# A change to a kernel

A Trainium2 kernel in raw Bass. Each change is traced through the code before it is run; then its result is given, and at the end why.

## The inputs

The reference program's inputs, by name, type and shape:

~~~text
x: float32 [8, 256, 128]
ctx_1024: float32 [8, 256, 128]
g_xattn: float32 [1]
g_ffn: float32 [1]
L0_xattn_Wq: float32 [128, 128]
L0_xattn_bq: float32 [128]
L0_xattn_Wk: float32 [128, 128]
L0_xattn_bk: float32 [128]
L0_xattn_Wv: float32 [128, 128]
L0_xattn_bv: float32 [128]
L0_xattn_Er: float32 [256, 8]
L0_ffn_gate_w: float32 [15, 128]
L0_ffn_fc1_w: float32 [15, 256, 128]
L0_ffn_fc1_b: float32 [15, 256]
L0_ffn_geglu_mult: float32 [15, 128]
L0_ffn_fc2_w: float32 [15, 128, 128]
L0_ffn_fc2_b: float32 [15, 128]
L0_ffn_s_fc1_w: float32 [512, 128]
L0_ffn_s_fc1_b: float32 [512]
L0_ffn_s_geglu_mult: float32 [256]
L0_ffn_s_fc2_w: float32 [128, 256]
L0_ffn_s_fc2_b: float32 [128]
~~~

## The kernel

This version passes the check below. Parts that the changes do not touch are left out, as marked.

~~~python
from contextlib import ExitStack
import concourse.bass as bass
from concourse import mybir
F32 = mybir.dt.float32
BF16 = mybir.dt.bfloat16
F16 = mybir.dt.float16
ALU = mybir.AluOpType
ACT = mybir.ActivationFunctionType
AX = mybir.AxisListType
B, S, D = 8, 256, 128
H, DH = 16, 8
QB = 16
HG = 128 // QB
G = H // HG
NB = S // QB
J = S // (2 * QB)
TT = S // 128
E, TOPK = 15, 3
EX = E + 2
EC = E + 1
PAIRS = B // 2
LEAD = 2
PT_ = 2 * S
UW = S - 1 + 2 * QB
PADS = 8 - TOPK
PAD_VALUE = 2.0
EPS = 1e-5
TOP_EPS = 1e-20
MASKED = -1e30
ATTENTION = [
    "S00", "ln1a", "W0", "S01", "W1", "S02", "W2", "W3", "S03", "ln1b", "W4", "S04", "W5", "tr1", "S05",
    "VW", "NW", "S06", "q", "S07", "k", "ln2b", "S10", "U0", "tr2", "S11", "U1", "v", "S12", "gate", "U2", "U3",
    "S13", "heads", "U4", "route", "S14", "U5", "S15", "V0", "N0", "mask", "S16", "comb", "S17",
]
UNITS = [(0, 0, 0, 1), (0, 0, 4, 3), (1, 0, 8, 5), (2, 1, 8, 5), (1, 0, 12, 7), (2, 1, 12, 7)]
SLOTS = [(0, 0, 0), (1, 1, 0), (2, 1, 1)]
def flamingo_block(nc, x, ctxT, g_xattn, g_ffn, wqT, bq, wkT, bk, wvT, bv, erw, gateT,
                   w1T, b1x, b1g, mult, w2T, b2, identity, identity16, head_mask, query_mask, causal, onehot, out):
    with ExitStack() as ctx:
        def sb(name, shape, dt=F32):
            return ctx.enter_context(nc.sbuf_tensor(name, shape, dt))
        def sem(name):
            return ctx.enter_context(nc.semaphore(name))
# ... lines 44 to 51 left out
        id_s, id16_s = sb("id_s", [128, 128]), sb("id16_s", [128, 128], F16)
        hm_s, qm_s = sb("hm_s", [128, 128], F16), sb("qm_s", [128, QB], F16)
        causal_f, causal_s = sb("causal_f", [2 * QB, 2, 128]), sb("causal_s", [2 * QB, 2, 128], BF16)
        oh_s = sb("oh_s", [3 * EC, E, 128], F16)
        g_s, tanh_s = sb("g_s", [128, 2]), sb("tanh_s", [128, 2])
# ... lines 57 to 65 left out
        q_s = sb("q_s", [128, 2, G, S], F16)
        k_h, k_l = sb("k_h", [128, 2, G, S], F16), sb("k_l", [64, 2, G, S], F16)
        q_over_heads = sb("q_over_heads", [128, 2, G, NB, 128], F16)
        q_spread_s = sb("q_spread_s", [128, 4 * HG, S], F16)
        q_over_queries = sb("q_over_queries", [128, 2, G, 2, NB, 128], F16)
        v_f, v_s = sb("v_f", [128, S]), sb("v_s", [128, 2, TT, H, 2 * DH + 1], F16)
        negmax = sb("negmax", [128, G, J, 2])
        p_f = sb("p_f", [128, 4, 2, S])
        p_s = sb("p_s", [128, G, 2 * J, 2, S], F16)
# ... lines 75 to 80 left out
        comb, comb_r, comb3 = (sb("comb", [128, TT, EC]), sb("comb_r", [128, TT, EC]),
                               sb("comb3", [128, TT, 3 * EC], F16))
# ... lines 83 to 88 left out
        q_dram = nc.dram_tensor("q_scratch", (2, G * 128, S), F16, kind="Internal").ap()
        sc = [ctx.enter_context(nc.psum_tensor(f"sc{i}", [128, 512], F32)) for i in range(4)]
        tp = [ctx.enter_context(nc.psum_tensor(f"tp{i}", [128, 512], F32)) for i in range(2)]
        acc = ctx.enter_context(nc.psum_tensor("acc", [128, 512], F32))
        misc = ctx.enter_context(nc.psum_tensor("misc", [128, 512], F32))
# ... lines 94 to 98 left out
        q_spread = [sem(f"q_spread{p}") for p in range(2)]
# ... lines 100 to 105 left out
        q_done, q_high, q_ready, k_done, k_high, k_ready, v_done, v_ready = (
            sem("q_done"), sem("q_high"), sem("q_ready"), sem("k_done"), sem("k_high"), sem("k_ready"),
            sem("v_done"), sem("v_ready"))
        heads_ready, queries_ready = sem("heads_ready"), sem("queries_ready")
        scores_done, max_ready, exp_ready, high_ready, low_ready = (
            sem("scores_done"), sem("max_ready"), sem("exp_ready"), sem("high_ready"), sem("low_ready"))
# ... lines 112 to 114 left out
        var2_ready, rstd2_ready, xn2_ready = sem("var2_ready"), sem("rstd2_ready"), sem("xn2_ready")
        tr2_done, x2_high, x2_ready, gate_done, logits_ready, probs_ready = (
            sem("tr2_done"), sem("x2_high"), sem("x2_ready"), sem("gate_done"), sem("logits_ready"),
            sem("probs_ready"))
        comb_ready, combT_done, combT_ready = sem("comb_ready"), sem("combT_done"), sem("combT_ready")
# ... lines 120 to 123 left out
        N_ATTN, N_MOE = 12, 8
        x_view = x.rearrange("b (t p) d -> p b t d", p=128)
        out_view = out.rearrange("b (t p) d -> p b t d", p=128)
        def unit(step):
            return step[0] == "W", int(step[0] == "W"), int(step[1])
        def copy_pt(eng, copy, b, g, u):
            eng.wait_ge(pt_done, len(UNITS) * (G * b + g) + u + 1)
            slot, _, blk, _ = UNITS[u]
            q0 = blk % 8 * QB
            dst = pt_s[:, slot, :, :, q0:q0 + 4 * QB].rearrange("p c h (k i) -> p (c h) k i", k=4)
            src = tp[u % 2][:, :].bitcast(F16).rearrange("p (k m i) -> p m k i", k=4, i=QB)
            copy(dst, src).then_inc(pt_ready[u % 2], 1)
        @block.sync
        def _(sp):
            def load_ctx(at, p):
                sp.dma_start(c_s[:, p, :], ctxT[:, bass.ds(at, S)]).then_inc(ctx_loaded[p], 16)
            def load_x(first, end, loaded):
                sp.dma_start(x_s[:, first:end, :].rearrange("p b (t d) -> p b t d", t=TT),
                             x_view[:, first:end]).then_inc(loaded, 16)
            def spread_q(b, p, k):
                sp.wait_ge(q_ready, b + 1)
                sp.wait_ge(queries_ready, b + 1)
                sp.dma_start(q_dram[p].rearrange("(g p) s -> p g s", g=G), q_s[:, p, :, :]).then_inc(q_stored[p], 16)
                sp.wait_ge(q_stored[p], 16 * (k + 1))
                src = q_dram[p].rearrange("(n d) s -> d n s", d=DH)
                for i in range(QB):
                    sp.dma_start(q_spread_s[i * DH:(i + 1) * DH, :, :], src).then_inc(q_spread[p], 16)
            sp.sem_inc(out_free, 1)
            load_x(0, 1, x0_loaded)
            sp.dma_start(id_s[:, :], identity).then_inc(attn_loaded, 16)
            sp.dma_start(wq_s[:, :, :], wqT).then_inc(attn_loaded, 16)
            sp.dma_start(bq_s[:, :], bq).then_inc(attn_loaded, 16)
            sp.dma_start(wk_s[:, :, :], wkT).then_inc(attn_loaded, 16)
            load_ctx(0, 0)
            for dst, src in ((bk_s, bk), (wv_s, wvT), (hm_s, head_mask), (qm_s, query_mask), (erw_s, erw),
                             (id16_s, identity16)):
                sp.dma_start(dst[:, :], src).then_inc(attn_loaded, 16)
            sp.dma_start(causal_f[:, :, :], causal).then_inc(attn_loaded, 16)
            sp.dma_start(bv_s[:, :], bv.partition_broadcast(128)).then_inc(attn_loaded, 16)
            load_ctx(S, 1)
            spread_q(0, 0, 0)
            load_x(1, B, x_loaded)
            for dst, src in ((gate_s, gateT), (b1x_s, b1x), (b1g_s, b1g), (mult_s, mult), (b2_s, b2)):
                sp.dma_start(dst[:, :], src).then_inc(moe_loaded, 16)
            for dst, src in ((w1_stage, w1T), (w2_s, w2T), (oh_s, onehot)):
                sp.dma_start(dst[:, :, :], src).then_inc(moe_loaded, 16)
            spread_q(1, 1, 0)
            with sp.Fori(0, PAIRS - 1) as i:
                even, odd, pair = sp.snap((2 * i + 2) * S), sp.snap((2 * i + 3) * S), sp.snap(2 * i)
                sp.wait_ge(v_ready, 2 * i + 1)
                load_ctx(even, 0)
                spread_q(2 * i + 2, 0, i + 1)
                sp.wait_ge(v_ready, 2 * i + 2)
                load_ctx(odd, 1)
                spread_q(2 * i + 3, 1, i + 1)
                sp.wait_ge(out_ready, i + 2)
                sp.dma_start(out_view[:, bass.ds(pair, 2)],
                             out_s.rearrange("p (b t d) -> p b t d", b=2, t=TT)).then_inc(out_stored, 16)
                sp.wait_ge(out_stored, 16 * (i + 1))
                sp.sem_inc(out_free, 1)
            sp.wait_ge(out_ready, PAIRS + 1)
            sp.dma_start(out_view[:, B - 2:B],
                         out_s.rearrange("p (b t d) -> p b t d", b=2, t=TT)).then_inc(out_stored, 16)
            sp.wait_ge(out_stored, 16 * PAIRS)
        @block.gpsimd
        def _(pool):
            nc.gpsimd.memset(half_s[:, :], -0.5).then_inc(half_ready, 1)
            pool.wait_ge(half_ready, 1)
            def rsqrt(v, r, ready_in, ready_out, b):
                pool.wait_ge(ready_in, b + 1)
                nc.gpsimd.tensor_tensor(r[:, :], v[:, :], half_s[:, :], ALU.pow).then_inc(ready_out, 1)
            def attention(b, front, tail):
                for step in ATTENTION:
                    if front and step == "ln1a":
                        rsqrt(var, rstd, var1_ready, rstd1_ready, b + 1)
                    if tail and step == "NW":
                        rsqrt(var2, rstd2, var2_ready, rstd2_ready, b - 1)
                    if step[0] == "S":
                        g, j = int(step[1]), int(step[2])
                        L = 2 * QB * (j + 1)
                        pool.wait_ge(high_ready, G * J * b + J * g + j + 1)
                        nc.gpsimd.tensor_tensor(p_s[:, g, 2 * j:2 * j + 2, 1, 0:L], p_f[:, j % 4, :, 0:L],
                                                p_s[:, g, 2 * j:2 * j + 2, 0, 0:L], ALU.subtract)\
                            .then_inc(low_ready, 1)
            rsqrt(var, rstd, var1_ready, rstd1_ready, 0)
            attention(0, True, False)
            with pool.Fori(0, PAIRS - 1) as i:
                attention(2 * i + 1, True, True)
                attention(2 * i + 2, True, True)
            attention(B - 1, False, True)
            rsqrt(var2, rstd2, var2_ready, rstd2_ready, B - 1)
        @block.scalar
        def _(act):
            act.dma_start(g_s[:, 0:1], g_xattn.partition_broadcast(128)).then_inc(gains_loaded, 16)
            act.dma_start(g_s[:, 1:2], g_ffn.partition_broadcast(128)).then_inc(gains_loaded, 16)
            act.wait_ge(gains_loaded, 32)
            nc.scalar.activation(tanh_s[:, :], g_s[:, :], ACT.Tanh).then_inc(gains_ready, 1)
            act.sem_inc(combT_ready, 1)
            act.sem_inc(yT_ready, 1)
            act.wait_ge(attn_loaded, 16 * N_ATTN)
            act.wait_ge(consts_ready, 1)
            def front_work(step, b, p):
                if step == "tr1":
                    act.wait_ge(tr1_done, b + 1)
                    nc.scalar.copy(xnT[:, :], misc[:, 0:S]).then_inc(xnT_ready, 1)
                if step in "qk":
                    done, dst, bias, high = ((q_done, q_s, bq_s, q_high) if step == "q" else
                                             (k_done, k_h, bk_s, k_high))
                    act.wait_ge(done, b + 1)
                    for g in range(G):
                        ins = nc.scalar.activation(dst[:, p, g, :], misc[:, g * S:(g + 1) * S], ACT.Identity,
                                                   bias=bias[:, g:g + 1])
                    ins.then_inc(high, 1)
            def tail_work(step, b, p):
                if step == "tr2":
                    act.wait_ge(tr2_done, b + 1)
                    nc.scalar.copy(x2_h[:, p * S:(p + 1) * S], misc[:, 0:S]).then_inc(x2_high, 1)
                if step == "route":
                    act.wait_ge(logits_ready, b + 1)
                    nc.scalar.activation(prob[:, :, :], logit[:, :, :], ACT.Exp).then_inc(probs_ready, 1)
                if step == "comb":
                    act.wait_ge(combT_done, b + 1)
                    nc.scalar.copy(comb3T[:, p * S:(p + 1) * S], misc[0:3 * EC, 0:S // 2].bitcast(F16))
                    nc.scalar.copy(combT[:, p * S:(p + 1) * S], misc[0:EC, S:2 * S]).then_inc(combT_ready, 1)
            def attention(b, p, front, tail):
                for step in ATTENTION:
                    if front:
                        front_work(step, b + 1, 1 - p)
                    if tail:
                        tail_work(step, b - 1, 1 - p)
                    if step[0] == "S":
                        g, j = int(step[1]), int(step[2])
                        n = G * J * b + J * g + j
                        act.wait_ge(max_ready, n + 1)
                        if not (isinstance(b, int) and n < 4):
                            act.wait_ge(low_ready, n - 3)
                        L = 2 * QB * (j + 1)
                        for c in range(2):
                            ins = nc.scalar.activation(p_f[:, j % 4, c, 0:L], sc[j % 4][:, c * S:c * S + L],
                                                       ACT.Exp, bias=negmax[:, g, j, c:c + 1])
                        ins.then_inc(exp_ready, 1)
                        act.wait_ge(exp_ready, n + 1)
                        nc.scalar.copy(p_s[:, g, 2 * j:2 * j + 2, 0, 0:L], p_f[:, j % 4, :, 0:L])\
                            .then_inc(high_ready, 1)
                    if step[0] in "UW" and int(step[1]) % 2 == 0:
                        before, g, u = unit(step)
                        if tail or not before:
                            copy_pt(act, nc.scalar.copy, b - before, g, u)
            def experts(i):
                for e in range(EX):
                    act.wait_ge(gate_half_done, EX * i + e + 1)
                    nc.scalar.activation(gelu_s[:, e % 2, :], sc[2 * (e % 2) + 1][:, :], ACT.Gelu,
                                         bias=b1g_s[:, e:e + 1]).then_inc(gelu_ready, 1)
                act.wait_ge(y_done, i + 1)
                nc.scalar.activation(yT, acc[:, :], ACT.Identity, scale=tanh_s[:, 1:2]).then_inc(yT_ready, 1)
            for step in ("tr1", "q", "k"):
                front_work(step, 0, 0)
            attention(0, 0, True, False)
            act.wait_ge(moe_loaded, 16 * N_MOE)
            act.wait_ge(w1_split, 1)
            with act.Fori(0, PAIRS - 1) as i:
                attention(2 * i + 1, 1, True, True)
                attention(2 * i + 2, 0, True, True)
                experts(i)
            attention(B - 1, 1, False, True)
            for u in (0, 2, 4):
                copy_pt(act, nc.scalar.copy, B - 1, 1, u)
            for step in ("tr2", "route", "comb"):
                tail_work(step, B - 1, 1)
            experts(PAIRS - 1)
        @block.vector
        def _(dve):
            def own(ins):
                dve.drain()
            dve.sem_inc(act_ready, 1)
            dve.sem_inc(out_ready, 1)
            dve.sem_inc(queries_ready, 1)
            def stats_of(b, st, m, v, ready):
                for t in range(TT):
                    ins = nc.vector.bn_stats(st[:, t, :], x_s[:, bass.ds(b, 1), t * 128:(t + 1) * 128])
                own(ins)
                for t in range(TT):
                    ins = nc.vector.bn_aggr(m[:, t, :], st[:, t, :])
                own(ins)
                nc.vector.tensor_scalar(v[:, :], m[:, :, 1], EPS, None, ALU.add).then_inc(ready, 1)
            def normalise(b, m, r, dst, ready):
                for t in range(TT):
                    ins = nc.vector.tensor_scalar(dst[:, t * 128:(t + 1) * 128],
                                                  x_s[:, bass.ds(b, 1), t * 128:(t + 1) * 128],
                                                  m[:, t, 0:1], r[:, t:t + 1], ALU.subtract, ALU.mult)
                ins.then_inc(ready, 1)
            def low_part(dst, src, bias, high, rows, p, ready):
                for g in range(G):
                    ins = nc.vector.scalar_tensor_tensor(out=dst[rows, p, g, :], in0=src[rows, g * S:(g + 1) * S],
                                                         scalar=bias[rows, g:g + 1], in1=high[rows, p, g, :],
                                                         op0=ALU.add, op1=ALU.subtract)
                ins.then_inc(ready, 1)
            def front_work(step, b, p, k):
                if step == "ln1a":
                    dve.wait_ge(x0_loaded if isinstance(b, int) and b == 0 else x_loaded, 16)
                    stats_of(b, stats, mv, var, var1_ready)
                if step == "ln1b":
                    dve.wait_ge(rstd1_ready, b + 1)
                    normalise(b, mv, rstd, xn, xn1_ready)
                if step == "q":
                    dve.wait_ge(q_high, b + 1)
                    low_part(q_s, misc, bq_s, q_s, slice(64, 128), p, q_ready)
                if step == "k":
                    dve.wait_ge(k_high, b + 1)
                    low_part(k_l, misc, bk_s, k_h, slice(0, 64), p, k_ready)
                if step == "heads":
                    for g in range(G):
                        ins = nc.vector.tensor_tensor(
                            q_over_heads[:, p, g, :, :].rearrange("p k (h i) -> p k h i", h=HG),
                            q_s[:, p, g, :].rearrange("p (k i) -> p k i", i=QB).unsqueeze(2)
                            .broadcast_to((128, NB, HG, QB)),
                            hm_s[:, :].rearrange("p (h i) -> p h i", h=HG).unsqueeze(1)
                            .broadcast_to((128, NB, HG, QB)), ALU.mult)
                    ins.then_inc(heads_ready, 1)
                if step == "mask":
                    dve.wait_ge(q_spread[p], 16 * QB * (k + 1))
                    for n in range(2 * G):
                        ins = nc.vector.tensor_tensor(
                            q_over_queries[:, p, n // 2, n % 2, :, :].rearrange("p k (h i) -> p k h i", h=HG),
                            q_spread_s[:, HG * n:HG * (n + 1), :].rearrange("p h (k i) -> p k h i", i=QB),
                            qm_s[:, :].unsqueeze(1).unsqueeze(1).broadcast_to((128, NB, HG, QB)), ALU.mult)
                    ins.then_inc(queries_ready, 1)
                if step == "v":
                    dve.wait_ge(v_done, b + 1)
                    own(nc.vector.tensor_tensor(v_f[:, :].rearrange("p (t f) -> p t f", t=TT),
                                                misc[:, 0:S].rearrange("p (t f) -> p t f", t=TT),
                                                bv_s[:, :].unsqueeze(1).broadcast_to((128, TT, D)), ALU.add))
                    vf = v_f[:, :].rearrange("p (n d) -> p n d", d=DH)
                    vs = v_s[:, p, :, :, :].rearrange("p t h d -> p (t h) d")
                    own(nc.vector.tensor_copy(vs[:, :, 0:DH], vf))
                    nc.vector.tensor_tensor(vs[:, :, DH:2 * DH], vf, vs[:, :, 0:DH], ALU.subtract)\
                        .then_inc(v_ready, 1)
            def tail_work(step, b, p):
                if step == "ln2b":
                    dve.wait_ge(rstd2_ready, b + 1)
                    normalise(b, mv2, rstd2, xn2, xn2_ready)
                if step == "tr2":
                    dve.wait_ge(x2_high, b + 1)
                    cols = slice(p * S, (p + 1) * S)
                    nc.vector.tensor_tensor(x2_l[:, cols], misc[:, 0:S], x2_h[:, cols],
                                            ALU.subtract).then_inc(x2_ready, 1)
                if step == "gate":
                    dve.wait_ge(gate_done, b + 1)
                    lg = misc[:, 0:TT * EC].rearrange("p (t e) -> p t e", t=TT)[:, :, 0:E]
                    own(nc.vector.tensor_reduce(ngate[:, :], lg, AX.X, ALU.max, negate=True))
                    nc.vector.tensor_tensor(logit[:, :, :], lg, ngate[:, :].unsqueeze(2).broadcast_to((128, TT, E)),
                                            ALU.add).then_inc(logits_ready, 1)
                if step == "route":
                    dve.wait_ge(probs_ready, b + 1)
                    own(nc.vector.tensor_reduce(psum_[:, :], prob[:, :, :], AX.X, ALU.add))
                    own(nc.vector.reciprocal(ngate[:, :], psum_[:, :]))
                    own(nc.vector.tensor_tensor(padded[:, :, 0:E], prob[:, :, :],
                                                ngate[:, :].unsqueeze(2).broadcast_to((128, TT, E)), ALU.mult))
                    for t in range(TT):
                        ins = nc.vector.max(top[:, t, :], padded[:, t, :])
                    own(ins)
                    for t in range(TT):
                        ins = nc.vector.match_replace(rest[:, t, :], top[:, t, :], padded[:, t, :], 0.0)
                    own(ins)
                    nc.vector.tensor_tensor(comb[:, :, 0:E], padded[:, :, 0:E], rest[:, :, 0:E], ALU.subtract)
                    own(nc.vector.tensor_reduce(psum_[:, :], top[:, :, PADS:8], AX.X, ALU.add))
                    own(nc.vector.tensor_scalar(psum_[:, :], psum_[:, :], TOP_EPS, None, ALU.add))
                    own(nc.vector.reciprocal(ngate[:, :], psum_[:, :]))
                    own(nc.vector.tensor_tensor(comb[:, :, 0:E], comb[:, :, 0:E],
                                                ngate[:, :].unsqueeze(2).broadcast_to((128, TT, E)), ALU.mult))
                    own(nc.vector.tensor_copy(comb3[:, :, 0:EC], comb[:, :, :]))
                    own(nc.vector.tensor_tensor(comb_r[:, :, :], comb[:, :, :], comb3[:, :, 0:EC], ALU.subtract))
                    own(nc.vector.tensor_copy(comb3[:, :, EC:2 * EC], comb_r[:, :, :]))
                    nc.vector.tensor_tensor(comb3[:, :, 2 * EC:], comb_r[:, :, :], comb3[:, :, EC:2 * EC],
                                            ALU.subtract).then_inc(comb_ready, 1)
            def normalise_heads(b, g):
                dve.wait_ge(pv_done, G * b + g + 1)
                pv = acc[:, 0:TT * HG * (2 * DH + 1)].rearrange("p (n d) -> p n d", d=2 * DH + 1)
                nc.vector.reciprocal(rden[:, :], pv[:, :, 2 * DH])
                own(nc.vector.tensor_reduce(pv_s[:, :, :],
                                            pv[:, :, 0:2 * DH].rearrange("p n (c d) -> p n d c", c=2), AX.X,
                                            ALU.add))
                nc.vector.tensor_tensor(attn[:, :, HG * g:HG * (g + 1), :],
                                        pv_s[:, :, :].rearrange("p (t h) d -> p t h d", t=TT),
                                        rden[:, :].rearrange("p (t h) -> p t h", t=TT).unsqueeze(3)
                                        .broadcast_to((128, TT, HG, DH)), ALU.mult).then_inc(pv_read, 1)
                if g == G - 1:
                    dve.drain()
                    xb = x_s[:, bass.ds(b, 1), :]
                    own(nc.vector.scalar_tensor_tensor(
                        out=xb, in0=attn[:, :, :, :].rearrange("p t h d -> p (t h d)").unsqueeze(1),
                        scalar=tanh_s[:, 0:1], in1=xb, op0=ALU.mult, op1=ALU.add))
                    stats_of(b, stats2, mv2, var2, var2_ready)
            def attention(b, p, k, front, tail):
                for step in ATTENTION:
                    if front:
                        front_work(step, b + 1, 1 - p, k + p)
                    if tail:
                        tail_work(step, b - 1, 1 - p)
                    if step[0] == "S":
                        g, j = int(step[1]), int(step[2])
                        dve.wait_ge(scores_done, G * J * b + J * g + j + 1)
                        pair = sc[j % 4][:, :].rearrange("p (c t) -> p c t", c=2)[:, :, 0:2 * QB * (j + 1)]
                        nc.vector.tensor_reduce(negmax[:, g, j, :], pair, AX.X, ALU.max,
                                                negate=True).then_inc(max_ready, 1)
                    if step[0] in "UW" and int(step[1]) % 2 == 1:
                        before, g, u = unit(step)
                        if tail or not before:
                            copy_pt(dve, nc.vector.tensor_copy, b - before, g, u)
                    if step == "N0":
                        normalise_heads(b, 0)
                    if step == "NW" and tail:
                        normalise_heads(b - 1, 1)
            def experts(i):
                for e in range(EX):
                    dve.wait_ge(gelu_ready, EX * i + e + 1)
                    dve.wait_ge(up_half_done, EX * i + e + 1)
                    dst = act1 if e < E else act2
                    ins = nc.vector.scalar_tensor_tensor(out=dst[:, e % 2, :], in0=sc[2 * (e % 2)][:, :],
                                                         scalar=b1x_s[:, e:e + 1], in1=gelu_s[:, e % 2, :],
                                                         op0=ALU.add, op1=ALU.mult)
                    if e < E:
                        own(ins)
                        ins = nc.vector.tensor_tensor(act2[:, e % 2, :], act1[:, e % 2, :], tp[e % 2][:, :],
                                                      ALU.mult)
                    ins.then_inc(act_ready, 1)
                dve.wait_ge(yback_done, i + 1)
                xp = x_s[:, bass.ds(2 * i, 2), :]
                nc.vector.tensor_tensor(out_s.rearrange("p (b f) -> p b f", b=2),
                                        misc[:, :].rearrange("p (b f) -> p b f", b=2), xp,
                                        ALU.add).then_inc(out_ready, 1)
            front_work("ln1a", 0, 0, 0)
            nc.vector.memset(v_s[:, :, :, :, 2 * DH:], 1.0)
            nc.vector.memset(padded[:, :, E:], PAD_VALUE)
            nc.vector.memset(comb[:, :, E:], 1.0)
            nc.vector.memset(p_s[:, :, :, :, :].bitcast(F32), 0.0)
            front_work("ln1b", 0, 0, 0)
            dve.wait_ge(attn_loaded, 16 * N_ATTN)
            nc.vector.tensor_scalar(wq_s[:, :, :], wq_s[:, :, :], DH ** -0.5, None, ALU.mult)
            nc.vector.tensor_scalar(bq_s[:, :], bq_s[:, :], DH ** -0.5, None, ALU.mult)
            nc.vector.tensor_copy(causal_s[:, :, :], causal_f[:, :, :])
            own(nc.vector.tensor_copy(erw_h[:, :], erw_s[:, :]))
            nc.vector.tensor_tensor(erw_l[:, :], erw_s[:, :], erw_h[:, :], ALU.subtract).then_inc(consts_ready, 1)
            for step in ("q", "k", "v", "heads", "mask"):
                front_work(step, 0, 0, 0)
            dve.wait_ge(gains_ready, 1)
            attention(0, 0, 0, True, False)
            dve.wait_ge(moe_loaded, 16 * N_MOE)
            nc.vector.tensor_copy(gate_h[:, :], gate_s[:, :])
            own(nc.vector.tensor_copy(w1_h[:, :, :], w1_stage))
            nc.vector.tensor_tensor(gate_l[:, :], gate_s[:, :], gate_h[:, :], ALU.subtract)
            nc.vector.tensor_tensor(w1_l[:, :, :], w1_stage, w1_h[:, :, :], ALU.subtract).then_inc(w1_split, 1)
            nc.vector.tensor_tensor(w2_s[:, :, :], w2_s[:, :, :],
                                    mult_s[:, :].unsqueeze(2).broadcast_to((128, EX, D)),
                                    ALU.mult).then_inc(w2_scaled, 1)
            with dve.Fori(0, PAIRS - 1) as i:
                attention(2 * i + 1, 1, i, True, True)
                attention(2 * i + 2, 0, i + 1, True, True)
                dve.wait_ge(out_free, i + 1)
                experts(i)
            attention(B - 1, 1, PAIRS - 1, False, True)
            for u in (1, 3, 5):
                copy_pt(dve, nc.vector.tensor_copy, B - 1, 1, u)
            normalise_heads(B - 1, 1)
            for step in ("ln2b", "tr2", "gate", "route"):
                tail_work(step, B - 1, 1)
            dve.wait_ge(out_free, PAIRS)
            experts(PAIRS - 1)
        @block.tensor
        def _(pe):
            mm = nc.tensor.matmul
            def three(out_, stat_h, stat_l, mov_h, mov_l, start=True, stop=True):
                mm(out_, stat_h, mov_h, start=start, stop=False)
                mm(out_, stat_h, mov_l, start=False, stop=False)
                return mm(out_, stat_l, mov_h, start=False, stop=stop)
            def front_work(step, b, p, k):
                if step == "tr1":
                    pe.wait_ge(xn1_ready, b + 1)
                    for t in range(TT):
                        ins = nc.tensor.transpose(misc[:, t * 128:(t + 1) * 128], xn[:, t * 128:(t + 1) * 128],
                                                  id_s[:, :])
                    ins.then_inc(tr1_done, 1)
                if step == "q":
                    pe.wait_ge(xnT_ready, b + 1)
                    for g in range(G):
                        ins = mm(misc[:, g * S:(g + 1) * S], wq_s[:, g, :], xnT[:, :], start=True, stop=True)
                    ins.then_inc(q_done, 1)
                if step == "k":
                    pe.wait_ge(q_ready, b + 1)
                    pe.wait_ge(ctx_loaded[p], 16 * (k + 1))
                    for g in range(G):
                        ins = mm(misc[:, g * S:(g + 1) * S], wk_s[:, g, :], c_s[:, p, :], start=True, stop=True)
                    ins.then_inc(k_done, 1)
                if step == "v":
                    pe.wait_ge(k_ready, b + 1)
                    for t in range(TT):
                        ins = mm(misc[:, t * 128:(t + 1) * 128], c_s[:, p, t * 128:(t + 1) * 128], wv_s[:, :],
                                 start=True, stop=True)
                    ins.then_inc(v_done, 1)
            def tail_work(step, b, p):
                if step == "tr2":
                    pe.wait_ge(xn2_ready, b + 1)
                    for t in range(TT):
                        ins = nc.tensor.transpose(misc[:, t * 128:(t + 1) * 128], xn2[:, t * 128:(t + 1) * 128],
                                                  id_s[:, :])
                    ins.then_inc(tr2_done, 1)
                if step == "gate":
                    pe.wait_ge(x2_ready, b + 1)
                    for t in range(TT):
                        cols = slice(p * S + t * 128, p * S + (t + 1) * 128)
                        ins = three(misc[:, t * EC:t * EC + E], x2_h[:, cols], x2_l[:, cols], gate_h[:, :],
                                    gate_l[:, :])
                    ins.then_inc(gate_done, 1)
                if step == "comb":
                    pe.wait_ge(comb_ready, b + 1)
                    for t in range(TT):
                        nc.tensor.transpose(misc[0:EC, S + t * 128:S + (t + 1) * 128], comb[:, t, :], id_s[:, :])
                    for t in range(TT):
                        ins = nc.tensor.transpose(misc[0:3 * EC, t * 64:(t + 1) * 64].bitcast(F16),
                                                  comb3[:, t, :], id16_s[:, :])
                    ins.then_inc(combT_done, 1)
            def scores(p, g, j):
                bank = sc[j % 4]
                L = 2 * QB * (j + 1)
                for c in range(2):
# ... lines 549 to 556 left out
                    ins = mm(bank[:, c * S + L - 2 * QB:c * S + L], causal_s[:, c, :], id16_s[0:2 * QB, 0:2 * QB],
                             start=False, stop=True)
                ins.then_inc(scores_done, 1)
            def transposes(b, g, u):
                slot, kt, blk, last = UNITS[u]
                pe.wait_ge(low_ready, G * J * b + J * g + last + 1)
                if not (isinstance(b, int) and b == 0 and g == 0 and u < 2):
                    pe.wait_ge(pt_ready[u % 2], 3 * (G * b + g) + u // 2)
                for n in range(4):
                    for c in range(2):
                        at = 64 * (2 * n + c)
                        ins = nc.tensor.transpose(tp[u % 2][:, at:at + 64].bitcast(F16),
                                                  p_s[:, g, blk + n, c, kt * 128:(kt + 1) * 128], id16_s[:, :])
                ins.then_inc(pt_done, 1)
# ... lines 571 to 583 left out
            def next_scores(b, p, n, after_experts=None):
                g, j = n // J, n % J
                if n == 0:
                    pe.wait_ge(heads_ready, b + 1)
                    pe.wait_ge(queries_ready, b + 2)
                    pe.wait_ge(k_ready, b + 1)
                    if after_experts is not None:
                        pe.wait_ge(act_ready, EX * after_experts + 1)
                if not (isinstance(b, int) and G * J * b + n < 4):
                    pe.wait_ge(exp_ready, G * J * b + n - 3)
                scores(p, g, j)
            def attention(b, p, k, front, tail, after_experts=None, ahead=False, next_ahead=False):
                if not ahead:
                    for n in range(LEAD):
                        next_scores(b, p, n, after_experts)
                for step in ATTENTION:
                    if step == ("tr1" if front else "tr2"):
                        pe.wait_ge(v_ready, b + 1)
                        if tail:
                            pe.wait_ge(combT_ready, b)
                        if after_experts is not None:
                            pe.wait_ge(out_ready, after_experts + 1)
                    if tail and front and step == "tr2":
                        pe.wait_ge(k_ready, b + 2)
                    if tail and front and step == "v":
                        pe.wait_ge(x2_ready, b)
                    if tail and front and step == "gate":
                        pe.wait_ge(v_ready, b + 2)
                    if tail and step == "comb":
                        pe.wait_ge(logits_ready, b)
                    if tail:
                        tail_work(step, b - 1, 1 - p)
                    if front:
                        front_work(step, b + 1, 1 - p, k + p)
                    if step[0] == "S":
                        n = J * int(step[1]) + int(step[2]) + LEAD
                        if n < G * J:
                            next_scores(b, p, n)
                        elif next_ahead:
                            next_scores(b + 1, 1 - p, n - G * J)
                    if step[0] in "UW":
                        before, g, u = unit(step)
                        if tail or not before:
                            transposes(b - before, g, u)
                    if step == "V0":
                        values(b, p, 0)
                    if step == "VW" and tail:
                        values(b - 1, 1 - p, 1, after_experts)
            def experts(i, b_last, groups):
                def up(e):
                    gate_bank, up_bank = sc[2 * (e % 2) + 1], sc[2 * (e % 2)]
                    if e >= 2:
                        pe.wait_ge(act_ready, EX * i + e)
                    three(gate_bank[:, :], w1_h[:, e, 128:256], w1_l[:, e, 128:256], x2_h[:, :], x2_l[:, :])\
                        .then_inc(gate_half_done, 1)
                    if e < E:
                        mm(tp[e % 2][:, :], oh_s[:, e, :], comb3T[:, :], start=True, stop=True)
                    three(up_bank[:, :], w1_h[:, e, 0:128], w1_l[:, e, 0:128], x2_h[:, :], x2_l[:, :])\
                        .then_inc(up_half_done, 1)
                def down(e):
                    pe.wait_ge(act_ready, EX * i + e + 2)
                    mm(acc[:, :], w2_s[:, e, :], act2[:, e % 2, :], start=(e == 0), stop=False)
                pe.wait_ge(combT_ready, 2 * i + 3)
                pe.wait_ge(exp_ready, G * J * (b_last + 1))
                for s in pt_ready:
                    pe.wait_ge(s, 3 * groups)
                pe.wait_ge(pv_read, groups)
                for e in range(EX):
                    up(e)
                    if e >= 1:
                        down(e - 1)
                down(EX - 1)
                mm(acc[:, :], b2_s[:, :], combT[:, :], start=False, stop=True).then_inc(y_done, 1)
                pe.wait_ge(yT_ready, i + 2)
                for n in range(2 * TT):
                    ins = nc.tensor.transpose(misc[:, n * 128:(n + 1) * 128], yT[:, n * 128:(n + 1) * 128], id_s[:, :])
                ins.then_inc(yback_done, 1)
# ... lines 661 to 682 left out
_ARGS = ["x", "ctxT", "g_xattn", "g_ffn", "wqT", "bq", "wkT", "bk", "wvT", "bv", "erw", "gateT", "w1T", "b1x",
         "b1g", "mult", "w2T", "b2", "identity", "identity16", "head_mask", "query_mask", "causal", "onehot"]
def kernel(**inputs):
# ... lines 686 to 703 left out
    mult = np.concatenate([a["L0_ffn_geglu_mult"], sm.reshape(2, 128)])
# ... lines 705 to 728 left out
    args = [nc.dram_tensor(f"in_{k}", arrays[f"in_{k}"].shape, mybir.dt.from_np(arrays[f"in_{k}"].dtype), kind="ExternalInput").ap() for k in _ARGS]
    out = nc.dram_tensor("out", (B, S, D), F32, kind="ExternalOutput").ap()
# ... lines 731 to 733 left out
~~~

## The check

Each version is built for the chip and then run in the instruction-level simulator with its race detector on. The run must end, and the outputs must be finite and agree with the reference within bounds. A version can fail by a data race, a semaphore race, a deadlock, NaN or inf, wrong values, a read of memory that it has not written, or a refusal by the build. The simulator fills memory that was never written with NaN and refuses most reads of bytes that still belong to an earlier tile.

## Change 1, to the kernel above

~~~diff
--- before.py
+++ after.py
@@ -19,7 +19,7 @@
 EX = E + 2
 EC = E + 1
 PAIRS = B // 2
-LEAD = 2
+LEAD = 3
 PT_ = 2 * S
 UW = S - 1 + 2 * QB
 PADS = 8 - TOPK
@@ -28,9 +28,10 @@
 TOP_EPS = 1e-20
 MASKED = -1e30
 ATTENTION = [
-    "S00", "ln1a", "W0", "S01", "W1", "S02", "W2", "W3", "S03", "ln1b", "W4", "S04", "W5", "tr1", "S05",
-    "VW", "NW", "S06", "q", "S07", "k", "ln2b", "S10", "U0", "tr2", "S11", "U1", "v", "S12", "gate", "U2", "U3",
-    "S13", "heads", "U4", "route", "S14", "U5", "S15", "V0", "N0", "mask", "S16", "comb", "S17",
+    "S00", "ln1a", "W0", "S01", "W1", "ln1b", "S02", "W2", "W3", "tr1", "S03", "W4", "S04", "q", "W5",
+    "S05", "ql", "VW", "NW", "S06", "k", "heads", "S07", "kl", "U0", "ln2b", "S10", "v", "U1", "tr2",
+    "S11", "mask0", "x2l", "S12", "U2", "U3", "gate", "mask1", "S13", "U4", "route", "mask2", "S14", "U5", "mask3",
+    "S15", "V0", "N0", "S16", "comb", "S17",
 ]
 UNITS = [(0, 0, 0, 1), (0, 0, 4, 3), (1, 0, 8, 5), (2, 1, 8, 5), (1, 0, 12, 7), (2, 1, 12, 7)]
 SLOTS = [(0, 0, 0), (1, 1, 0), (2, 1, 1)]
@@ -133,6 +134,15 @@
             dst = pt_s[:, slot, :, :, q0:q0 + 4 * QB].rearrange("p c h (k i) -> p (c h) k i", k=4)
             src = tp[u % 2][:, :].bitcast(F16).rearrange("p (k m i) -> p m k i", k=4, i=QB)
             copy(dst, src).then_inc(pt_ready[u % 2], 1)
+        def mask(eng, ops, b, p, k, n):
+            if n == 0:
+                eng.wait_ge(q_spread[p], 16 * QB * (k + 1))
+            ins = ops.tensor_tensor(
+                q_over_queries[:, p, n // 2, n % 2, :, :].rearrange("p k (h i) -> p k h i", h=HG),
+                q_spread_s[:, HG * n:HG * (n + 1), :].rearrange("p h (k i) -> p k h i", i=QB),
+                qm_s[:, :].unsqueeze(1).unsqueeze(1).broadcast_to((128, NB, HG, QB)), ALU.mult)
+            if n == 2 * G - 1:
+                ins.then_inc(queries_ready, 1)
         @block.sync
         def _(sp):
             def load_ctx(at, p):
@@ -187,17 +197,20 @@
             sp.wait_ge(out_stored, 16 * PAIRS)
         @block.gpsimd
         def _(pool):
+            pool.sem_inc(queries_ready, 1)
             nc.gpsimd.memset(half_s[:, :], -0.5).then_inc(half_ready, 1)
             pool.wait_ge(half_ready, 1)
             def rsqrt(v, r, ready_in, ready_out, b):
                 pool.wait_ge(ready_in, b + 1)
                 nc.gpsimd.tensor_tensor(r[:, :], v[:, :], half_s[:, :], ALU.pow).then_inc(ready_out, 1)
-            def attention(b, front, tail):
+            def attention(b, p, k, front, tail):
                 for step in ATTENTION:
                     if front and step == "ln1a":
                         rsqrt(var, rstd, var1_ready, rstd1_ready, b + 1)
                     if tail and step == "NW":
                         rsqrt(var2, rstd2, var2_ready, rstd2_ready, b - 1)
+                    if front and step[:4] == "mask":
+                        mask(pool, nc.gpsimd, b + 1, 1 - p, k + p, int(step[4]))
                     if step[0] == "S":
                         g, j = int(step[1]), int(step[2])
                         L = 2 * QB * (j + 1)
@@ -206,11 +219,11 @@
                                                 p_s[:, g, 2 * j:2 * j + 2, 0, 0:L], ALU.subtract)\
                             .then_inc(low_ready, 1)
             rsqrt(var, rstd, var1_ready, rstd1_ready, 0)
-            attention(0, True, False)
+            attention(0, 0, 0, True, False)
             with pool.Fori(0, PAIRS - 1) as i:
-                attention(2 * i + 1, True, True)
-                attention(2 * i + 2, True, True)
-            attention(B - 1, False, True)
+                attention(2 * i + 1, 1, i, True, True)
+                attention(2 * i + 2, 0, i + 1, True, True)
+            attention(B - 1, 1, PAIRS - 1, False, True)
             rsqrt(var2, rstd2, var2_ready, rstd2_ready, B - 1)
         @block.scalar
         def _(act):
@@ -226,7 +239,7 @@
                 if step == "tr1":
                     act.wait_ge(tr1_done, b + 1)
                     nc.scalar.copy(xnT[:, :], misc[:, 0:S]).then_inc(xnT_ready, 1)
-                if step in "qk":
+                if step in ("q", "k"):
                     done, dst, bias, high = ((q_done, q_s, bq_s, q_high) if step == "q" else
                                              (k_done, k_h, bk_s, k_high))
                     act.wait_ge(done, b + 1)
@@ -245,6 +258,11 @@
                     act.wait_ge(combT_done, b + 1)
                     nc.scalar.copy(comb3T[:, p * S:(p + 1) * S], misc[0:3 * EC, 0:S // 2].bitcast(F16))
                     nc.scalar.copy(combT[:, p * S:(p + 1) * S], misc[0:EC, S:2 * S]).then_inc(combT_ready, 1)
+            def high_part(b, n):
+                g, j = n // J, n % J
+                L = 2 * QB * (j + 1)
+                act.wait_ge(exp_ready, G * J * b + n + 1)
+                nc.scalar.copy(p_s[:, g, 2 * j:2 * j + 2, 0, 0:L], p_f[:, j % 4, :, 0:L]).then_inc(high_ready, 1)
             def attention(b, p, front, tail):
                 for step in ATTENTION:
                     if front:
@@ -262,9 +280,10 @@
                             ins = nc.scalar.activation(p_f[:, j % 4, c, 0:L], sc[j % 4][:, c * S:c * S + L],
                                                        ACT.Exp, bias=negmax[:, g, j, c:c + 1])
                         ins.then_inc(exp_ready, 1)
-                        act.wait_ge(exp_ready, n + 1)
-                        nc.scalar.copy(p_s[:, g, 2 * j:2 * j + 2, 0, 0:L], p_f[:, j % 4, :, 0:L])\
-                            .then_inc(high_ready, 1)
+                        if g or j:
+                            high_part(b, J * g + j - 1)
+                        if g == G - 1 and j == J - 1:
+                            high_part(b, G * J - 1)
                     if step[0] in "UW" and int(step[1]) % 2 == 0:
                         before, g, u = unit(step)
                         if tail or not before:
@@ -297,7 +316,6 @@
                 dve.drain()
             dve.sem_inc(act_ready, 1)
             dve.sem_inc(out_ready, 1)
-            dve.sem_inc(queries_ready, 1)
             def stats_of(b, st, m, v, ready):
                 for t in range(TT):
                     ins = nc.vector.bn_stats(st[:, t, :], x_s[:, bass.ds(b, 1), t * 128:(t + 1) * 128])
@@ -325,13 +343,14 @@
                 if step == "ln1b":
                     dve.wait_ge(rstd1_ready, b + 1)
                     normalise(b, mv, rstd, xn, xn1_ready)
-                if step == "q":
+                if step == "ql":
                     dve.wait_ge(q_high, b + 1)
                     low_part(q_s, misc, bq_s, q_s, slice(64, 128), p, q_ready)
-                if step == "k":
+                if step == "kl":
                     dve.wait_ge(k_high, b + 1)
                     low_part(k_l, misc, bk_s, k_h, slice(0, 64), p, k_ready)
                 if step == "heads":
+                    dve.wait_ge(q_ready, b + 1)
                     for g in range(G):
                         ins = nc.vector.tensor_tensor(
                             q_over_heads[:, p, g, :, :].rearrange("p k (h i) -> p k h i", h=HG),
@@ -340,14 +359,6 @@
                             hm_s[:, :].rearrange("p (h i) -> p h i", h=HG).unsqueeze(1)
                             .broadcast_to((128, NB, HG, QB)), ALU.mult)
                     ins.then_inc(heads_ready, 1)
-                if step == "mask":
-                    dve.wait_ge(q_spread[p], 16 * QB * (k + 1))
-                    for n in range(2 * G):
-                        ins = nc.vector.tensor_tensor(
-                            q_over_queries[:, p, n // 2, n % 2, :, :].rearrange("p k (h i) -> p k h i", h=HG),
-                            q_spread_s[:, HG * n:HG * (n + 1), :].rearrange("p h (k i) -> p k h i", i=QB),
-                            qm_s[:, :].unsqueeze(1).unsqueeze(1).broadcast_to((128, NB, HG, QB)), ALU.mult)
-                    ins.then_inc(queries_ready, 1)
                 if step == "v":
                     dve.wait_ge(v_done, b + 1)
                     own(nc.vector.tensor_tensor(v_f[:, :].rearrange("p (t f) -> p t f", t=TT),
@@ -362,7 +373,7 @@
                 if step == "ln2b":
                     dve.wait_ge(rstd2_ready, b + 1)
                     normalise(b, mv2, rstd2, xn2, xn2_ready)
-                if step == "tr2":
+                if step == "x2l":
                     dve.wait_ge(x2_high, b + 1)
                     cols = slice(p * S, (p + 1) * S)
                     nc.vector.tensor_tensor(x2_l[:, cols], misc[:, 0:S], x2_h[:, cols],
@@ -414,18 +425,26 @@
                         out=xb, in0=attn[:, :, :, :].rearrange("p t h d -> p (t h d)").unsqueeze(1),
                         scalar=tanh_s[:, 0:1], in1=xb, op0=ALU.mult, op1=ALU.add))
                     stats_of(b, stats2, mv2, var2, var2_ready)
-            def attention(b, p, k, front, tail):
+            def maximum(b, n):
+                g, j = n // J, n % J
+                dve.wait_ge(scores_done, G * J * b + n + 1)
+                pair = sc[j % 4][:, :].rearrange("p (c t) -> p c t", c=2)[:, :, 0:2 * QB * (j + 1)]
+                nc.vector.tensor_reduce(negmax[:, g, j, :], pair, AX.X, ALU.max,
+                                        negate=True).then_inc(max_ready, 1)
+            def attention(b, p, k, front, tail, ahead=False, next_ahead=False):
+                if not ahead:
+                    maximum(b, 0)
                 for step in ATTENTION:
                     if front:
                         front_work(step, b + 1, 1 - p, k + p)
                     if tail:
                         tail_work(step, b - 1, 1 - p)
                     if step[0] == "S":
-                        g, j = int(step[1]), int(step[2])
-                        dve.wait_ge(scores_done, G * J * b + J * g + j + 1)
-                        pair = sc[j % 4][:, :].rearrange("p (c t) -> p c t", c=2)[:, :, 0:2 * QB * (j + 1)]
-                        nc.vector.tensor_reduce(negmax[:, g, j, :], pair, AX.X, ALU.max,
-                                                negate=True).then_inc(max_ready, 1)
+                        n = J * int(step[1]) + int(step[2]) + 1
+                        if n < G * J:
+                            maximum(b, n)
+                        elif next_ahead:
+                            maximum(b + 1, 0)
                     if step[0] in "UW" and int(step[1]) % 2 == 1:
                         before, g, u = unit(step)
                         if tail or not before:
@@ -464,8 +483,10 @@
             nc.vector.tensor_copy(causal_s[:, :, :], causal_f[:, :, :])
             own(nc.vector.tensor_copy(erw_h[:, :], erw_s[:, :]))
             nc.vector.tensor_tensor(erw_l[:, :], erw_s[:, :], erw_h[:, :], ALU.subtract).then_inc(consts_ready, 1)
-            for step in ("q", "k", "v", "heads", "mask"):
+            for step in ("ql", "kl", "v", "heads"):
                 front_work(step, 0, 0, 0)
+            for n in range(2 * G):
+                mask(dve, nc.vector, 0, 0, 0, n)
             dve.wait_ge(gains_ready, 1)
             attention(0, 0, 0, True, False)
             dve.wait_ge(moe_loaded, 16 * N_MOE)
@@ -477,15 +498,15 @@
                                     mult_s[:, :].unsqueeze(2).broadcast_to((128, EX, D)),
                                     ALU.mult).then_inc(w2_scaled, 1)
             with dve.Fori(0, PAIRS - 1) as i:
-                attention(2 * i + 1, 1, i, True, True)
-                attention(2 * i + 2, 0, i + 1, True, True)
+                attention(2 * i + 1, 1, i, True, True, next_ahead=True)
+                attention(2 * i + 2, 0, i + 1, True, True, ahead=True)
                 dve.wait_ge(out_free, i + 1)
                 experts(i)
             attention(B - 1, 1, PAIRS - 1, False, True)
             for u in (1, 3, 5):
                 copy_pt(dve, nc.vector.tensor_copy, B - 1, 1, u)
             normalise_heads(B - 1, 1)
-            for step in ("ln2b", "tr2", "gate", "route"):
+            for step in ("ln2b", "x2l", "gate", "route"):
                 tail_work(step, B - 1, 1)
             dve.wait_ge(out_free, PAIRS)
             experts(PAIRS - 1)
@@ -604,10 +625,6 @@
                         if after_experts is not None:
                             pe.wait_ge(out_ready, after_experts + 1)
                     if tail and front and step == "tr2":
-                        pe.wait_ge(k_ready, b + 2)
-                    if tail and front and step == "v":
-                        pe.wait_ge(x2_ready, b)
-                    if tail and front and step == "gate":
                         pe.wait_ge(v_ready, b + 2)
                     if tail and step == "comb":
                         pe.wait_ge(logits_ready, b)
~~~

### Trace

1. The hunks, in order.
- `LEAD` 2 to 3: PE issues scores three ahead into `sc[j % 4]`.
- `ATTENTION`: new order; new names `ql`, `kl`, `x2l`, `mask0..3`.
- `mask(...)` helper: `q_over_queries`, `q_spread_s`, `qm_s`, `q_spread`, `queries_ready`.
- Pool: initial `queries_ready` increment, masks, new arguments.
- ACT: tuple test for q/k; `high_part` delayed one score.
- DVE: initial increment removed; `ql`/`kl`/`x2l` renames; `heads` wait; mask block removed; `maximum` one score ahead; prologue, loop flags and epilogue.
- PE: waits on `k_ready`, `x2_ready`, `v_ready` before tr2, v, gate rearranged.

2. PE lead. At step n, PE issues score n+3, waiting `exp_ready >= 16b + n`, so exp n-1, the last reader of that bank, is done. Score 5 goes to `sc[1]` and waits for exp 1. The exp followed `max_ready`, so the DVE read is finished as well. After the experts, scores 0, 1, 2 take three banks. The n = 0 wait `act_ready >= EX * after_experts + 1` covers every expert read, because DVE consumes both the up bank and the gelu. The PE call lines and the body of `scores` are partly left out; the printed guards suffice for the banks.

3. DVE `maximum`. Before a non-ahead block it takes score 0; step n takes n+1. At n = 7 it takes score 8, issued at PE step 5. At n = 15 with `next_ahead` it takes score 0 of b+1, which PE places at step 13 where it runs ahead. Counts in blocks 2i+1 and 2i+2: score 0 once, 1..15 once each. Can `negmax[0,0]` be overwritten while exp (b,0) reads it? Score (b+1,0) waited for exp (b,12), which closes it.

4. ACT `high_part`. Step 0: exp 0. Step 1: exp 1, high 0. Step 8: exp 8, high 7. Step 15: exp 15, high 14, high 15. That makes sixteen increments. Exp n reuses `p_f` slot n % 4 after `low_ready >= n - 3`, meaning low n-4; low n-4 waited for high n-4, issued at step n-3. No cycle: exp 4 needs low 0, which needs high 0 from step 1. The read of `p_f` in each high copy follows its own `exp_ready` wait.

5. `p_s` reuse. High (b,0) overwrites blocks that U0..U5 of b-1 read. PE issues U5 before S15, hence before any score of b; high (b,0) follows exp (b,1), whose score completed after those transposes, as the Trainium skill on TensorE states that matmuls complete in program order. For g = 1, high 8 is at S11, after W4 was observed through `pt_done` and W5 through later scores. No overlap.

6. Pool blocked on later ACT work. Pool at step n needs high n, hence ACT step n+1.
- ln1a: Pool S00 needs exp 1, needing max 1, taken by DVE at S00. DVE then waits for `rstd1_ready` at ln1b after its max 2; nothing in exp 1 needs ln1b.
- NW: Pool S05 needs exp 6; max 6 is taken at DVE S05. DVE NW then gives `var2_ready`, and ln2b comes after S07.
- PE S15 issues (b+1,0) when ahead, waiting `queries_ready >= b + 3`. `mask3` is behind Pool S14 (n = 12), needing high 12, hence exp 13. Max 13 is at DVE S14, and score 13 was issued at PE S12. ACT reaches exp 13 after U4 and route, which need only PE steps before S15. It also needs low 9, before mask0. The chain ends.

7. Mask counts. `queries_ready`: 1 from Pool, 2 from the DVE prologue, 3 from mask(1), m+2 for mask(m). Could the start value 1 come from either engine? DVE increments only after `q_spread[0] >= 256`, whose DMAs followed sp's wait for 1; Pool's increment is therefore first. Store m waits m+1, so mask(m-1) has read `q_spread_s`. Pool block 0: p' = 1, k = 0, threshold 256; block 1: p' = 0, threshold 512; block 6: p' = 1, k = 3, threshold 1024. sp's `spread_q(7, 1, 3)` is the fourth on that semaphore.

8. Mask operands on Pool. All three are fp16 in SBUF with three free dims [16, 8, 16]; PSUM is not touched. Pool never waits `attn_loaded` for `qm_s`: is the load ordered? Its `q_spread` wait follows sp's `q_ready` wait, which follows DVE's `attn_loaded >= 192`. Only n = 3 increments. The Trainium skill on GPSIMD says each core starts the next instruction after finishing its own share, and completion joins all eight, so the last mask's completion covers the earlier ones for every core. No Pool instruction reads another core's fresh partitions. `q_over_queries[1-p]` was last read by scores of b-1, finished before `high_ready` of block b.

9. `misc` order on PE is tr1, q, k, v, tr2, gate, comb. Guards: q waits `xnT_ready`; k waits `q_ready`, which DVE raises after `q_high`; v waits `k_ready`; tr2 waits `v_ready >= b + 2`, i.e. v of block b+1; gate waits `x2_ready` in `tail_work`; comb waits `logits_ready`; the next tr1 waits `combT_ready >= b`, which is comb of block b-2. Removed waits: `k_ready b+2` before tr2 is now implied by v; `x2_ready` before v is moot as tr2 follows v; `v_ready` moved to tr2. At b = 7 tr2 waits `v_ready >= 8` by the first branch. Every handoff keeps a reader-to-writer edge.

10. Front and tail chains for cycles. DVE ql waits `q_high`; ACT q sits after S04, PE q after S04, and ACT tr1 after W3 needs PE tr1, which needs ln1b after W1. PE k after S06 needs ql, placed before VW. DVE kl after S07 needs ACT k after S06. DVE v after S10 needs PE v, which needs kl. x2l after S11 needs ACT tr2 after U1. Each producer stands earlier in the list than its consumer.

11. Moved buffers. `heads` reads `q_s` after `q_ready`, which its own low part raised; the added wait supplies the same-engine edge. `v_s[1-p]` is rewritten at v, after NW saw `pv_done` for values of b-1. `xn` is rewritten at ln1b after the previous q chain. `q_s[1-p]` was read by the store of b-1; masks of b-1 and its scores precede ACT's write. `k_h`/`k_l` follow scores of b-1 likewise.

12. Names. ACT uses `step in ("q", "k")`, so `ql` and `kl` do not match. `x2l` and `mask0` start with neither S, U nor W. ACT and PE still use `tr2`; DVE's epilogue uses `x2l`. The DVE prologue runs ql, kl, v, heads and four masks, raising `queries_ready` once. PE's prologue and loop calls are in omitted lines.

13. Weighing. No fault was found. The riskiest access is Pool's mask write, together with PE's step-13 wait on it. It closes through `max_ready` for score 13 at DVE S14 and `pe.wait_ge(queries_ready, b + 2)`. Remaining doubt lies in the omitted PE calls and builder rules. The forecast is a pass.

Verdict before the run: it passes the check (chance of passing: 87 in 100).

### Result

The version passed the check.

## Why change 1 passed

A near version failed with a data race:

~~~text
RaceCondition: Single-core race (core 0)
READ(q_s) without proper synchronization with prior op WRITE(q_s) which is DVE instruction #44, but this READ is only synchronized with DVE instructions through #41.
Prior Instruction I-1279 : DVE TensorScalarPtr wait:S[q_high]>=2 out=[dt.float16@q_s_set+66048:[[1024, 64], [1, 256]]] in=[dt.float32@misc_set+32768:[[512, 64], [1, 256]], dt.float32@bq_s_set+128:[[2, 64], [1, 1]], dt.float16@q_s_set+66048:[[1024, 64], [1, 256]]] op0=AluOpType.add reverse0=False op1=AluOpType.subtract reverse1=False apply_transpose=False is_tensor_scalar_addr=False is_scalar_tensor_tensor=True is_tensor_tensor_scan=False negate_second_output=False 
[cut]
~~~

From that version to this one:

~~~diff
--- before.py
+++ after.py
@@ -351,4 +351,5 @@
                     low_part(k_l, misc, bk_s, k_h, slice(0, 64), p, k_ready)
                 if step == "heads":
+                    dve.wait_ge(q_ready, b + 1)
                     for g in range(G):
                         ins = nc.vector.tensor_tensor(
~~~

The easiest place to break was `heads`. It reads all of `q_s[:, p, g, :]`, while `ql` on the same engine has just written rows 64 to 128.

In the passing kernel, `v` stood between DVE's `q` and `heads`. Its `own(...)` calls drain the engine, so the old order needed no wait. The new list puts `heads` after `k` and before `kl` and `v`. In block 0, `tail` is False, so `NW` and its drains are skipped too. Only the `maximum` of "S06" then lies between `ql` and `heads`, and it does not drain.

The near version lacks only `dve.wait_ge(q_ready, b + 1)`. The message names the write of `q_s` as I-1279 with `wait:S[q_high]>=2`, which is b = 1, the front work of block 0. It says the read is synchronized only through DVE #41 while the write is #44. The reader's own line is cut, but the added hunk makes it almost surely `heads`. `low_part` increments `q_ready` on its last write, so value 2 covers both writes.

The deciding rule is the checker's, from the message: a same-engine read after write needs an edge. The skill page on VectorE agrees, though it measured that one intervening op removed the stale read. Harm from the near version on a chip is therefore unclear and was not run.

The trace in hindsight. Step 11 decided it: "the added wait supplies the same-engine edge" is the fact that the near run confirms. It did not say that block 0 skips `NW`, or that the old drains in `v` were the former protection.

Step 10 is false in "Each producer stands earlier in the list than its consumer": PE and ACT share the entries "tr1", "q", "k", "tr2" and "comb", and PE and DVE share "v" and "gate". No cycle follows, since PE does not wait within the entry for its consumer.

The counts in steps 3, 4, 6 and 7 recompute correctly; "S15" is n = 13, where score 16 is issued. Steps 2 and 12 touch left-out PE lines. In the simulator, the pass settles the doubt about those calls and the builder's rules.

To carry over. When a step list is reordered, check each DVE read that moved closer to its DVE write for the drains or waits that used to lie between, including the first block where tail work and its drains are skipped.
